# A change to a kernel

A Trainium2 kernel in Tile for eight cores. Each change is traced through the code before it is run; then its result is given, and at the end why.

## The inputs

From the reference program:

~~~python
kernel_name = 'mk_hybrid_d1_jaxref_r8_ff60ff'
~~~

The reference program's inputs, by name, type and shape, before any split over the cores:

~~~text
L0_attn_a_x: bfloat16 [8, 256, 256]
L0_attn_a_q_a_w: bfloat16 [192, 256]
L0_attn_a_q_b_w: bfloat16 [2048, 192]
L0_attn_a_kv_a_w: bfloat16 [128, 256]
L0_attn_a_kv_b_w: bfloat16 [3072, 64]
L0_attn_a_o_w: bfloat16 [256, 2048]
L0_attn_b_wq: bfloat16 [256, 16, 128]
L0_attn_b_wk: bfloat16 [256, 16, 128]
L0_attn_b_wv: bfloat16 [256, 16, 128]
L0_attn_b_wo: bfloat16 [16, 128, 256]
L0_ffn_Wg: bfloat16 [8, 256, 256]
L0_ffn_Wu: bfloat16 [8, 256, 256]
L0_ffn_Wd: bfloat16 [8, 256, 256]
L0_ffn_Wr: bfloat16 [256, 8]
L0_ffn_temperature: bfloat16 [1]
~~~

## The kernel

This version passes the check below.

~~~python
from collections import deque
import numpy as np
import ml_dtypes
from concourse import mybir
import concourse.bass as bass
F = mybir.dt.float32
B = mybir.dt.bfloat16
A = mybir.ActivationFunctionType
O = mybir.AluOpType
E = mybir.EngineType
BF = ml_dtypes.bfloat16
CENTER = 1.0 / np.e
LOWER = 0.5 - np.log(4.0 / 3.0)
def input_shard_spec():
    every = ("core_a", "core_b", "hbm")
    return {"L0_attn_a_x": (every, None, None), "L0_attn_a_o_w": (None, every)}
def _consts():
    ident = np.eye(128, dtype=np.float32)
    perm = np.zeros((128, 384), np.float32)
    for j in range(64):
        perm[j, j] = perm[j, 64 + j] = 1.0
        perm[64 + j, 128 + j] = perm[64 + j, 192 + j] = 1.0
    for i in range(32):
        for base in (256, 320):
            perm[64 + 2 * i + 1, base + 2 * i] = -1.0
            perm[64 + 2 * i, base + 2 * i + 1] = 1.0
    t = np.arange(256, dtype=np.float32)[None, :]
    tha = (1.0 / 10000.0 ** (np.arange(0, 64, 2, dtype=np.float32) / 64)).astype(np.float32)
    anga = tha[(np.arange(128) % 64) // 2][:, None] * t
    thb = np.power(np.float32(10000.0), -np.arange(64, dtype=np.float32) / 64)
    angb = thb[np.arange(128) % 64][:, None] * t
    c0 = np.concatenate([ident, perm], 1).astype(BF)
    c1 = np.concatenate([np.cos(anga), np.sin(anga), np.cos(angb), np.sin(angb), -np.sin(angb)], 1).astype(BF)
    return c0, c1
def kernel(tc, ins, outs):
    nc = tc.nc
    V, S, G, T = nc.vector, nc.scalar, nc.gpsimd, nc.tensor
    out = outs[0]
    c0, c1 = _consts()
    c0d = nc.inline_tensor(c0, name="const_perm")
    c1d = nc.inline_tensor(c1, name="const_rope")
    with tc.sbuf_pool(name="wts", bufs=1) as wp, tc.sbuf_pool(name="acts", bufs=1) as ap_, \
            tc.sbuf_pool(name="work", bufs=4) as wk, tc.sbuf_pool(name="work6", bufs=6) as wk6, tc.sbuf_pool(name="work8", bufs=10) as w8, tc.sbuf_pool(name="work2", bufs=2) as w2p, tc.sbuf_pool(name="small", bufs=4) as sm, tc.psum_pool(name="ps", bufs=8) as pp:
        def ps(shape, dt=F):
            return pp.tile(shape, dt, tag="ps", name="ps")
        def bc(ap, n):
            return ap.unsqueeze(1).to_broadcast([128, n, ap.shape[-1]])
        ow = wp.tile([128, 2, 256], B, name="ow")
        nc.gpsimd.dma_start(out=ow[:], in_=ins["L0_attn_a_o_w"].rearrange("(c p) f -> p c f", p=128))
        kvbv = wp.tile([128, 2, 64], B, name="kvbv")
        pid = nc.gpsimd.partition_id()
        mine_v = ins["L0_attn_a_kv_b_w"].rearrange("(r i j) c -> r j i c", i=2, j=192)[bass.ds(pid, 1), 64:192]
        nc.gpsimd.dma_start(out=kvbv[:], in_=mine_v.rearrange("o j i c -> (o j) i c"))
        x0 = ap_.tile([128, 2, 256], B, name="x0")
        nc.sync.dma_start(out=x0[:], in_=ins["L0_attn_a_x"][0].rearrange("(t p) e -> p t e", p=128))
        C0 = wp.tile([128, 512], B, name="C0")
        nc.scalar.dma_start(out=C0[:], in_=c0d[:, :])
        kva = wp.tile([128, 256], B, name="kva")
        nc.sync.dma_start(out=kva[:], in_=ins["L0_attn_a_kv_a_w"][:, :])
        qa = wp.tile([96, 2, 256], B, name="qa")
        nc.scalar.dma_start(out=qa[:], in_=ins["L0_attn_a_q_a_w"].rearrange("(t p) e -> p t e", p=96))
        kvb = ins["L0_attn_a_kv_b_w"].rearrange("(h j) c -> j h c", j=192)
        bd = wp.tile([128, 16, 128], B, name="bd")
        nc.scalar.dma_start(out=bd[0:64, :, 0:64], in_=kvb[0:64])
        qb = [wp.tile([128, 4, 192], B, name=f"qb{g}") for g in range(4)]
        qbv = ins["L0_attn_a_q_b_w"].rearrange("(h p) r -> p h r", p=128)
        C1 = wp.tile([128, 5, 256], B, name="C1")
        c1v = c1d[:, :].rearrange("p (a t) -> p a t", a=5)
        for g in range(4):
            nc.sync.dma_start(out=qb[g][:], in_=qbv[:, g * 4:(g + 1) * 4, :])
            if g == 0:
                nc.sync.dma_start(out=C1[:, 0:2, :], in_=c1v[:, 0:2, :])
        wr = wp.tile([128, 2, 8], B, name="wr")
        nc.sync.dma_start(out=wr[:], in_=ins["L0_ffn_Wr"].rearrange("(c p) e -> p c e", p=128))
        tmp_t = wp.tile([128, 1], B, name="tmp_t")
        nc.sync.dma_start(out=tmp_t[:], in_=ins["L0_ffn_temperature"][None, :].to_broadcast([128, 1]))
        wg = wp.tile([128, 2, 8, 256], B, name="wg")
        wu = wp.tile([128, 2, 8, 256], B, name="wu")
        wd = wp.tile([128, 2, 8, 256], B, name="wd")
        for e0 in (0, 4):
            for wt, nm in ((wg, "L0_ffn_Wg"), (wu, "L0_ffn_Wu"), (wd, "L0_ffn_Wd")):
                for c in range(2):
                    nc.sync.dma_start(out=wt[:, c, e0:e0 + 4, :],
                                      in_=ins[nm][e0:e0 + 4].rearrange("e (c p) f -> c p e f", p=128)[c])
        nc.sync.dma_start(out=C1[:, 2:5, :], in_=c1v[:, 2:5, :])
        wq = wp.tile([128, 2, 2, 16, 64], B, name="wq")
        wk_ = wp.tile([128, 2, 2, 16, 64], B, name="wk")
        wv = wp.tile([128, 2, 2048], B, name="wv")
        wo = wp.tile([128, 16, 256], B, name="wo")
        for wt, nm in ((wq, "L0_attn_b_wq"), (wk_, "L0_attn_b_wk")):
            src = ins[nm].rearrange("(c p) h (eo d) -> c p eo h d", p=128, eo=2)
            for c in range(2):
                for eo in range(2):
                    nc.sync.dma_start(out=wt[:, c, eo], in_=src[c][:, eo])
        nc.sync.dma_start(out=wv[:], in_=ins["L0_attn_b_wv"].rearrange("(c p) h d -> p c (h d)", p=128))
        nc.sync.dma_start(out=wo[:], in_=ins["L0_attn_b_wo"].rearrange("h p m -> p h m"))
        ident = C0[:, 0:128]
        perm = C0[:, 128:512]
        cosa, sina, cosb = C1[:, 0, :], C1[:, 1, :], C1[:, 2, :]
        sinpm = C1[:, 3:5, :]
        msched = tc.manual_schedule(engines={E.PE, E.Activation, E.DVE, E.Pool})
        msched.__enter__()
        wrm = wp.tile([128, 512], B, name="wrm")
        V.memset(wrm[:], 0.0)
        mhalf = wp.tile([128, 1], F, name="mhalf")
        G.memset(mhalf[:], -0.5)
        V.memset(bd[0:64, :, 64:128], 0.0)
        V.memset(bd[64:128, :, 0:64], 0.0)
        m8c = [wp.tile([128, 8], F, name=f"m8c{i}") for i in range(2)]
        for m in m8c:
            V.memset(m[:], -2.0)
        cbias = wp.tile([128, 1], F, name="cbias")
        V.memset(cbias[:], 0.5 - CENTER)
        dmy = wp.tile([128, 1], F, name="dmy")
        V.memset(dmy[:], 0.0)
        cv = ap_.tile([128, 2, 65], B, name="cv")
        vs = [ap_.tile([128, 16, 129], B, name=f"vs{t}") for t in range(2)]
        wr32 = wp.tile([128, 2, 8], F, name="wr32")
        id32 = wp.tile([128, 128], F, name="id32")
        hrtmp = wp.tile([128, 1], F, name="hrtmp")
        def preload(func):
            S.activation(sm.tile([128, 1], F, name="dmo", tag="dmo")[:], dmy[:], func)
        pw_ = ps([128, 512])
        def warm(n):
            for _ in range(n):
                T.matmul(pw_[:], lhsT=wrm[:, 0:128], rhs=wrm[:], start=True, stop=True)
        bg = deque()
        def tick(n=1):
            for _ in range(n):
                if bg:
                    bg.popleft()()
        def flush():
            while bg:
                tick()
        def ln_ops(xt, xn):
            st = sm.tile([128, 6], F, name="st", tag="st")
            mv = sm.tile([128, 2], F, name="mv", tag="mv")
            rs = sm.tile([128, 1], F, name="rs", tag="rs")
            return [
                lambda: V.bn_stats(st[:], xt),
                lambda: V.bn_aggr(mv[:], st[:]),
                lambda: (V.tensor_scalar(rs[:], mv[:, 1:2], 1e-5, None, op0=O.add),
                         G.tensor_tensor(rs[:], rs[:], mhalf[:], op=O.pow)),
                lambda: V.tensor_scalar(xn[:], xt, mv[:, 0:1], rs[:], op0=O.subtract, op1=O.mult),
            ]
        def lnT(xn, xnT, x32=None):
            pt = ps([128, 2, 128], xn.dtype)
            for c in range(2):
                T.transpose(pt[:, c, :], xn[:, c * 128:(c + 1) * 128], ident if x32 is None else id32[:])
            S.copy(xnT, pt[:])
            if x32 is not None:
                S.copy(x32, pt[:])
        def route_ops(x32, t, wb):
            def tl(nm, n=8):
                return sm.tile([128, n], F, name=nm, tag="r_" + nm)
            th, nd, m1, w0, mx, mr, fb, se = [tl(n) for n in ("th", "nd", "m1", "w0", "mx", "mr", "fb", "se")]
            tt = tl("tt", 16)
            ws, ne, S1 = [tl(n, 1) for n in ("ws", "ne", "S1")]
            w = sm.tile([128, 8], B, name="w", tag="r_w")
            def spread(e0):
                pw = ps([128, 4, 128])
                for j in range(4):
                    T.matmul(pw[:, j, :], lhsT=w[:, e0 + j:e0 + j + 1].to_broadcast([128, 128]), rhs=ident, start=True, stop=True)
                S.copy(wb[:, e0:e0 + 4, :], pw[:])
            def first():
                z = ps([128, 8])
                for c in range(2):
                    T.matmul(z[:], lhsT=x32[:, c, :], rhs=wr32[:, c, :], start=c == 0, stop=c == 1)
                S.activation(th[:], z[:], A.Tanh, scale=hrtmp[:])
            return [
                first,
                lambda: (S.activation(nd[:], th[:], A.Abs, scale=0.5, bias=cbias[:]),
                         V.tensor_scalar(m1[:], th[:], 2.0 * LOWER - 1.0, None, op0=O.is_ge)),
                lambda: (S.activation(tt[:, 0:8], nd[:], A.Tanh, scale=5.0),
                         S.activation(tt[:, 8:16], nd[:], A.Tanh, scale=0.5 / 0.3),
                         V.scalar_tensor_tensor(m1[:], th[:], 0.0, m1[:], op0=O.is_le, op1=O.mult)),
                lambda: V.tensor_scalar(tt[:], tt[:], 1.0, 0.5, op0=O.add, op1=O.mult),
                lambda: V.reciprocal(tt[:], tt[:]),
                lambda: (V.max(mx[:], tt[:, 8:16]),
                         V.scalar_tensor_tensor(w0[:], tt[:, 0:8], 1.0, m1[:], op0=O.subtract, op1=O.mult, accum_out=ws[:])),
                lambda: V.tensor_copy(m8c[t][:, 0:2], mx[:, 0:2]),
                lambda: (V.match_replace(out=mr[:], in_to_replace=m8c[t][:], in_values=tt[:, 8:16], imm_value=1.0),
                         V.tensor_scalar(ne[:], ws[:], 1e-8, None, op0=O.is_lt)),
                lambda: V.tensor_tensor(fb[:], tt[:, 8:16], mr[:], op=O.subtract),
                lambda: V.scalar_tensor_tensor(se[:], fb[:], ne[:], w0[:], op0=O.mult, op1=O.add, accum_out=S1[:]),
                lambda: V.tensor_scalar(S1[:], S1[:], 1e-8, None, op0=O.max),
                lambda: V.reciprocal(S1[:], S1[:]),
                lambda: V.tensor_scalar(w[:], se[:], S1[:], None, op0=O.mult),
            ], (lambda: spread(0), lambda: spread(4))
        def gu(xnT, e, hU, between=lambda: None):
            pg = ps([128, 2, 2, 128])
            for i, wt in enumerate((wg, wu)):
                for f in range(2):
                    for c in range(2):
                        T.matmul(pg[:, i, f, :], lhsT=wt[:, c, e, f * 128:(f + 1) * 128], rhs=xnT[:, c, :], start=c == 0, stop=c == 1)
            sg = wk6.tile([128, 2, 128], B, name="sg", tag="s1")
            S.activation(sg[:], pg[:, 0], A.Silu)
            between()
            V.tensor_tensor(hU[:], pg[:, 1], sg[:], op=O.mult)
        def weigh(en, hT, hU, wb, e):
            en.tensor_tensor(hT[:], hU[:], bc(wb[:, e, :], 2), op=O.mult)
        def down(po, hT, e):
            for f in range(2):
                T.matmul(po[:], lhsT=hT[:, f, :], rhs=wd[:, f, e, :], start=e == 0 and f == 0, stop=e == 7 and f == 1)
        def ffn_plain(xs, xo):
            for t in range(2):
                xn = w2p.tile([128, 256], F, name="xnp", tag="accP0")
                xnT = wk.tile([128, 2, 128], B, name="xnTp", tag="t1")
                x32 = w2p.tile([128, 2, 128], F, name="x32p", tag="accP1")
                wb = wk.tile([128, 8, 128], B, name="wbp", tag="wbp", bufs=1)
                for op in ln_ops(xs[t][:], xn):
                    op()
                lnT(xn, xnT[:], x32[:])
                ops, sp = route_ops(x32, t, wb)
                for op in (*ops, *sp):
                    op()
                po = ps([128, 256])
                for e in range(8):
                    hT = wk.tile([128, 2, 128], B, name="hTp", tag="t2")
                    gu(xnT, e, hT)
                    weigh(V, hT, hT, wb, e)
                    down(po, hT, e)
                V.tensor_tensor(xo[t][:], po[:], xs[t][:], op=O.add)
        def ffn(xs, xo, first, mid, pool_until, lnT1_at, z1_at, s0_at, s1_at, after=None, next_ln=None, fill=0):
            N = 16
            xn = [w2p.tile([128, 256], F, name="xn32", tag="xn32") for _ in range(2)]
            xnT = [w2p.tile([128, 2, 128], B, name="xnT", tag="xnTf") for _ in range(2)]
            x32 = [w2p.tile([128, 2, 128], F, name="x32", tag="x32") for _ in range(2)]
            wb = [w2p.tile([128, 8, 128], B, name="wb", tag="wb") for _ in range(2)]
            hU, hT, po = {}, {}, {}
            first(xn[0])
            lnT(xn[0], xnT[0][:], x32[0][:])
            l1 = ln_ops(xs[1][:], xn[1])
            (r0, s0), (r1, s1) = [route_ops(x32[t], t, wb[t]) for t in range(2)]
            todo_w, todo_d = deque(), deque()
            n = 0
            while n < N or todo_w or todo_d:
                if n == 1:
                    bg.extend(r0)
                if n == lnT1_at:
                    warm(fill)
                    lnT(xn[1], xnT[1][:], x32[1][:])
                if n == z1_at:
                    bg.extend(r1)
                if n == s1_at:
                    flush()
                    for f in s1:
                        f()
                if n == s0_at:
                    for f in s0:
                        f()
                nd = len(todo_d)
                for _ in range(2 if n < 12 else 3):
                    if not todo_w or n <= (s0_at if todo_w[0] < 8 else s1_at - 1):
                        break
                    m = todo_w.popleft()
                    hT[m] = wk.tile([128, 2, 128], B, name="hT", tag="s3")
                    weigh(G if m % 2 == 0 and m < pool_until else V, hT[m], hU.pop(m), wb[m // 8], m % 8)
                    todo_d.append(m)
                mid(n, l1)
                if n < N:
                    hU[n] = w8.tile([128, 2, 128], B, name="hU", tag="s2")
                    todo_w.append(n)
                    gu(xnT[n // 8], n % 8, hU[n], lambda: tick(1))
                    if n == N - 1 and after is not None:
                        preload(after)
                for _ in range(min(2 if n < 12 else 3, nd)):
                    m = todo_d.popleft()
                    t, e = divmod(m, 8)
                    if e == 0:
                        po[t] = ps([128, 256])
                    down(po[t], hT.pop(m), e)
                    if e == 7:
                        V.tensor_tensor(xo[t][:], po[t][:], xs[t][:], op=O.add)
                        if t == 0 and next_ln is not None:
                            bg.extendleft(([*next_ln[:3], *[lambda: None] * 2, next_ln[3]])[::-1])
                            tick(2)
                    tick(1)
                tick(2)
                n += 1
            flush()
        warm(6)
        xnA = [w2p.tile([128, 256], B, name="xnb", tag="xnb") for t in range(2)]
        la, lb = [ln_ops(x0[:, t, :], xnA[t]) for t in range(2)]
        la[0](); lb[0](); la[1](); lb[1](); la[2](); lb[2]()
        V.tensor_copy(bd[64:128, :, 64:128], ident[64:128, 64:128].unsqueeze(1).to_broadcast([64, 16, 64]))
        la[3](); lb[3]()
        G.memset(cv[:, :, 64:65], 1.0)
        for t in range(2):
            G.memset(vs[t][:, :, 128:129], 1.0)
        qaT = wp.tile([128, 2, 256], B, name="qaT")
        kw = wp.tile([128, 2, 384], B, name="kw")
        for c in range(2):
            pk = ps([128, 384])
            T.matmul(pk[:], lhsT=kva[:, c * 128:(c + 1) * 128], rhs=perm, start=True, stop=True)
            S.copy(kw[:, c, :], pk[:])
        pt = ps([128, 2, 192], B)
        for c in range(2):
            for t in range(2):
                T.transpose(pt[:, c, t * 96:(t + 1) * 96], qa[:, t, c * 128:(c + 1) * 128], ident[0:96, 0:96])
        S.copy(qaT[:, :, 0:192], pt[:])
        S.copy(qaT[:, :, 192:256], pt[:, :, 128:192])
        wvo = wp.tile([128, 8, 256], B, name="wvo")
        def prep_wvo():
            po = ps([128, 2, 256], B)
            for i in range(2):
                for c in range(2):
                    T.transpose(po[:, i, c * 128:(c + 1) * 128], ow[:, c, i * 128:(i + 1) * 128], ident)
            owT = wp.tile([128, 2, 256], B, name="owT")
            V.tensor_copy(owT[:], po[:])
            yield
            pw = ps([128, 256])
            for i in range(2):
                T.matmul(pw[64 * i:64 * i + 64, :], lhsT=kvbv[:, i, :], rhs=owT[:, i, :], start=True, stop=True)
            wm = wp.tile([128, 256], B, name="wm")
            S.copy(wm[:], pw[:])
            with tc.collective(replica_groups=[list(range(8))], shared_outs=[wvo[:]], sems=1) as cc:
                cc.remote_dma_broadcast_einops(wvo[:], wm[:], remote_sem=cc.sems[0], repeat="R p f -> S p R f")
                cc.wait_inc(cc.sems[0], 16, acquire=[wvo[:]])
            yield
        share = prep_wvo()
        next(share)
        xnTa = ap_.tile([128, 2, 256], B, name="xnTa")
        for t in range(2):
            lnT(xnA[t], xnTa[:, :, t * 128:(t + 1) * 128])
        w2a = [wp.tile([128, 2, 4, 64], B, name=f"w2a{g}") for g in range(4)]
        w2b = [wp.tile([128, 4, 64], B, name=f"w2b{g}") for g in range(4)]
        def w2prep(*gs):
            for g in gs:
                pa = ps([128, 4, 2, 64])
                for j in range(4):
                    T.matmul(pa[:, j], lhsT=qb[g][:, j, 0:128], rhs=bd[:, 4 * g + j, :], start=True, stop=True)
                S.copy(w2a[g][:].rearrange("p k h d -> p h k d"), pa[:])
            for g in gs:
                pb = ps([128, 4, 64])
                for j in range(4):
                    for k in range(2):
                        T.matmul(pb[64 * k:64 * k + 64, j], lhsT=qb[g][:, j, 128:192], rhs=bd[:, 4 * g + j, 64 * k:64 * k + 64], start=True, stop=True)
                V.tensor_copy(w2b[g][:], pb[:])
        pq = ps([128, 2, 256])
        for m in range(2):
            for c in range(2):
                T.matmul(pq[:, m, :], lhsT=qaT[:, c, m * 128:(m + 1) * 128], rhs=xnTa[:, c, :], start=c == 0, stop=c == 1)
        xq = ap_.tile([128, 2, 256], B, name="xq")
        S.copy(xq[:], pq[:])
        w2prep(0)
        next(share)
        pkk = ps([128, 2, 256])
        pkc = ps([128, 512])
        for m in range(2):
            for c in range(2):
                T.matmul(pkk[:, m, :], lhsT=kw[:, c, (m + 1) * 128:(m + 2) * 128], rhs=xnTa[:, c, :], start=c == 0, stop=c == 1)
        for c in range(2):
            T.matmul(pkc[:, 0:256], lhsT=kw[:, c, 0:128], rhs=xnTa[:, c, :], start=c == 0, stop=c == 1)
        for t in range(2):
            for c in range(2):
                T.matmul(pkc[:, 256 + t * 64:256 + (t + 1) * 64], lhsT=xnTa[:, c, t * 128:(t + 1) * 128], rhs=kw[:, c, 0:64], start=c == 0, stop=c == 1)
        kc = ap_.tile([128, 256], B, name="kc")
        k1 = ap_.tile([128, 256], B, name="k1")
        k2 = ap_.tile([128, 256], B, name="k2")
        kt_ = ap_.tile([128, 4, 256], B, name="kt")
        V.tensor_tensor(kt_[:, 0:2, :], pkk[:], bc(cosa, 2), op=O.mult)
        V.tensor_tensor(kt_[:, 2:4, :], pkk[:], bc(sina, 2), op=O.mult)
        S.copy(kc[:], pkc[:, 0:256])
        S.copy(cv[:, :, 0:64], pkc[:, 256:384].rearrange("p (t c) -> p t c", t=2))
        V.tensor_tensor(k1[:], kt_[:, 0, :], kt_[:, 3, :], op=O.add)
        V.tensor_tensor(k2[:], kt_[:, 2, :], kt_[:, 1, :], op=O.subtract)
        pta, on, oTa, ptb, onb, oTb = [], [], [], [], [], []
        def alloc_a():
            pta[:] = [[ap_.tile([128, 2, 2, 128], B, name=f"pta{t}_{i}", tag=f"pt{8 * t + i}") for i in range(8)] for t in range(2)]
            on[:] = [ap_.tile([128, 16, 64], B, name=f"ona{t}", tag=f"on{t}") for t in range(2)]
            oTa[:] = [ap_.tile([128, 8, 128], B, name=f"oTa{t}", tag=f"oT{t}") for t in range(2)]
        def alloc_b():
            ptb[:] = [[ap_.tile([128, 2, 128 * (t + 1)], B, name=f"ptb{t}_{i}", tag=f"pt{8 * t + i}") for i in range(8)] for t in range(2)]
            onb[:] = [ap_.tile([128, 16, 128], B, name=f"onb{t}", tag=f"on{t}") for t in range(2)]
            oTb[:] = [ap_.tile([128, 16, 128], B, name=f"oTb{t}", tag=f"oT{t}") for t in range(2)]
        alloc_a()
        recA = ap_.tile([128, 2, 16], F, name="recA")
        qs = {}
        def a_q(*gs):
            pcr = {g: (ps([128, 2, 256]), ps([128, 2, 256])) for g in gs}
            for g in gs:
                pc, pr = pcr[g]
                for j in range(2):
                    T.matmul(pc[:, j], lhsT=w2a[g][:, 0, 2 * j:2 * j + 2, :], rhs=xq[:, 0, :], start=j == 0, stop=False)
                    T.matmul(pr[:, j], lhsT=w2a[g][:, 1, 2 * j:2 * j + 2, :], rhs=xq[:, 0, :], start=j == 0, stop=False)
            for g in gs:
                pc, pr = pcr[g]
                for j in range(2):
                    T.matmul(pc[:, j], lhsT=w2b[g][0:64, 2 * j:2 * j + 2, :], rhs=xq[0:64, 1, :], start=False, stop=j == 1)
                    T.matmul(pr[:, j], lhsT=w2b[g][64:128, 2 * j:2 * j + 2, :], rhs=xq[64:128, 1, :], start=False, stop=j == 1)
                qc = wk.tile([128, 2, 256], B, name="qc", tag="t1")
                q1 = wk.tile([128, 2, 256], B, name="q1", tag="t2")
                q2 = wk.tile([128, 2, 256], B, name="q2", tag="t3")
                S.copy(qc[:], pc[:])
                V.tensor_tensor(q1[:], pr[:], bc(cosa, 2), op=O.mult)
                V.tensor_tensor(q2[:], pr[:], bc(sina, 2), op=O.mult)
                qs[g] = (qc, q1, q2)
        def a_pt(t, h, kt):
            return pta[t][2 * (h // 4) + h % 2][:, (h % 4) // 2, kt, :]
        def a_s(t, j):
            sc = [ps([128, 2, 2, 128]) for _ in range(2)]
            for a in range(2):
                for k in range(2):
                    for n, (kk, qq) in enumerate(zip((kc, k1, k2), qs[j])):
                        for h in range(2):
                            r = slice(64 * h, 64 * h + 64)
                            T.matmul(sc[h][:, a, k, :], lhsT=kk[r, k * 128:(k + 1) * 128], rhs=qq[r, a, t * 128:(t + 1) * 128], start=n == 0, stop=n == 2)
            for h in range(2):
                S.activation(pta[t][2 * j + h][:], sc[h][:], A.Exp)
        def a_av(t, j):
            po = ps([128, 4, 65])
            for i in range(4):
                for k in range(2):
                    T.matmul(po[:, i, :], lhsT=a_pt(t, 4 * j + i, k), rhs=cv[:, k, :], start=k == 0, stop=k == 1)
            rc = recA[:, t, 4 * j:4 * j + 4]
            V.reciprocal(rc, po[:, :, 64])
            V.tensor_tensor(on[t][:, 4 * j:4 * j + 4, :], po[:, :, 0:64], rc.unsqueeze(2).to_broadcast([128, 4, 64]), op=O.mult)
        def a_T(t, p0, np_):
            pt = ps([128, np_, 128], B)
            for j in range(np_):
                p = p0 + j
                T.transpose(pt[:, j, :], on[t][:, 2 * p:2 * p + 2, :], ident)
            (V.tensor_copy if t == 0 else S.copy)(oTa[t][:, p0:p0 + np_, :], pt[:])
        po_a = {}
        def a_o(t, p0, np_, xin, xo):
            if p0 == 0:
                po_a[t] = ps([128, 256])
            for p in range(p0, p0 + np_):
                T.matmul(po_a[t][:], lhsT=oTa[t][:, p, :], rhs=wvo[:, p, :], start=p == 0, stop=p == 7)
            if p0 + np_ == 8:
                V.tensor_tensor(xo[:], po_a[t][:], xin, op=O.add)
        def xt(nm, dt=F):
            return [ap_.tile([128, 256], dt, name=f"{nm}_{t}") for t in range(2)]
        x1, x2, x3, mine = xt("x1"), xt("x2"), xt("x3"), xt("mine", B)
        def a_to(t, j):
            a_o(t, 2 * j, 2, x0[:, t, :], x1[t])
        w2prep(1)
        a_q(0)
        w2prep(2, 3)
        a_q(1)
        a_s(0, 0)
        a_q(2)
        a_s(0, 1)
        a_av(0, 0)
        a_q(3)
        a_s(0, 2)
        a_av(0, 1)
        a_T(0, 0, 2)
        a_s(0, 3)
        a_s(1, 0)
        a_av(0, 2)
        a_T(0, 2, 2)
        a_av(0, 3)
        a_to(0, 0)
        V.tensor_copy(id32[:], ident)
        V.tensor_copy(wr32[:], wr[:])
        V.reciprocal(hrtmp[:], tmp_t[:])
        V.tensor_scalar(hrtmp[:], hrtmp[:], 0.5, None, op0=O.mult)
        a_s(1, 1)
        a_T(0, 4, 2)
        a_T(0, 6, 2)
        a_s(1, 2)
        a_to(0, 1)
        a_av(1, 0)
        a_to(0, 2)
        a_s(1, 3)
        preload(A.Silu)
        a_to(0, 3)
        a_T(1, 0, 2)
        def first1(xn):
            ops = ln_ops(x1[0][:], xn)
            for f in ops[:3]:
                f()
            a_av(1, 1)
            warm(3)
            ops[3]()
            a_av(1, 2)
            a_T(1, 2, 2)
            warm(1)
        cnt = wp.tile([128, 4], F, name="cnt")
        ones = wp.tile([128, 1], F, name="ones")
        V.memset(ones[:], 1.0)
        flag = wp.tile([1, 1], mybir.dt.int32, name="flag")
        def in_range(i, r):
            n = r.shape[1]
            ge = sm.tile([128, 32], F, name="ge", tag="ge")
            V.tensor_scalar(ge[:, 0:n], r, 1e-20, None, op0=O.is_ge)
            V.scalar_tensor_tensor(ge[:, 0:n], r, 1e20, ge[:, 0:n], op0=O.is_le, op1=O.mult, accum_out=cnt[:, i:i + 1])
        def find_flag():
            pf = ps([128, 1])
            for i in range(3):
                T.matmul(pf[0:1, :], lhsT=cnt[:, i:i + 1], rhs=ones[:], start=i == 0, stop=i == 2)
            V.tensor_scalar(flag[:], pf[0:1, :], 8191.5, None, op0=O.is_lt)
        xnB = [w2p.tile([128, 256], B, name="xnb", tag="xnb") for t in range(2)]
        xnTb = [ap_.tile([128, 2, 128], B, name=f"xnTb{t}") for t in range(2)]
        def mid1(n, l1):
            if n == 0:
                a_to(1, 0)
                a_av(1, 3)
                a_T(1, 4, 2)
            if n == 1:
                a_to(1, 1)
                a_T(1, 6, 2)
                a_to(1, 2)
            if n == 2:
                a_to(1, 3)
                for f in l1[:3]:
                    f()
            if n == 3:
                l1[3]()
            if n == 16:
                in_range(0, recA[:].rearrange("p a b -> p (a b)"))
            if n == 16:
                flush()
                lnT(xnB[0], xnTb[0][:])
            if n in (16, 17):
                b_step(n - 16)
        alloc_b()
        recB = ap_.tile([128, 2, 16], F, name="recB")
        qk2 = [ap_.tile([128, 2, 2, 2, 256], B, name=f"qk{i}", tag=f"big{i}") for i in range(4)]
        qk = [qk2[p // 2][:, p % 2] for p in range(8)]
        def b_qk(p, t, pool_add):
            ts = slice(t * 128, (t + 1) * 128)
            pe = ps([128, 2, 2, 128])
            for i, wt in enumerate((wq, wk_)):
                for eo in range(2):
                    for c in range(2):
                        T.matmul(pe[:, i, eo, :], lhsT=wt[:, c, eo, 2 * p:2 * p + 2, :], rhs=xnTb[t][:, c, :], start=c == 0, stop=c == 1)
            qe = wk.tile([128, 4, 128], B, name="qe", tag="t1")
            ca = wk.tile([128, 2, 2, 128], B, name="ca", tag="t2")
            sb_ = wk.tile([128, 2, 2, 128], B, name="sb_", tag="t3")
            S.copy(qe[:], pe[:].rearrange("p a b t -> p (a b) t"))
            def mul():
                V.tensor_tensor(ca[:].rearrange("p a b t -> p (a b) t"), qe[:], bc(cosb[:, ts], 4), op=O.mult)
                V.tensor_tensor(sb_[:], qe[:].rearrange("p (a b) t -> p a b t", a=2), sinpm[:, :, ts].unsqueeze(1).to_broadcast([128, 2, 2, 128]), op=O.mult)
            def add():
                (G if pool_add else V).tensor_tensor(qk[p][:, :, :, ts], ca[:], sb_[:, :, ::-1, :], op=O.add)
            return mul, add
        def b_v(t, g):
            pv = ps([128, 512])
            for c in range(2):
                T.matmul(pv[:], lhsT=xnTb[t][:, c, :], rhs=wv[:, c, g * 512:(g + 1) * 512], start=c == 0, stop=c == 1)
            S.copy(vs[t][:, 4 * g:4 * g + 4, 0:128], pv[:].rearrange("p (h d) -> p h d", h=4))
        def b_pt(t, h, kt):
            return ptb[t][2 * (h // 4) + h % 2][:, (h % 4) // 2, kt * 128:(kt + 1) * 128]
        def b_s(t, j):
            sc = [ps([128, 2, t + 1, 128]) for _ in range(2)]
            for a in range(2):
                for kt in range(t + 1):
                    for eo in range(2):
                        for h in range(2):
                            r = slice(64 * h, 64 * h + 64)
                            T.matmul(sc[h][:, a, kt, :], lhsT=qk[2 * j + a][r, 1, eo, kt * 128:(kt + 1) * 128],
                                     rhs=qk[2 * j + a][r, 0, eo, t * 128:(t + 1) * 128], start=eo == 0, stop=eo == 1)
            for h in range(2):
                pt = ptb[t][2 * j + h]
                S.activation(pt[:], sc[h][:].rearrange("p a k q -> p a (k q)"), A.Exp, scale=1.0 / 128.0)
                dg = pt[:, :, t * 128:(t + 1) * 128]
                G.affine_select(dg, dg, pattern=[[0, 2], [1, 128]], compare_op=O.is_ge, fill=0.0, base=0, channel_multiplier=-1)
        def b_av(t, p):
            po = ps([128, 2, 129])
            for i in range(2):
                for kt in range(t + 1):
                    T.matmul(po[:, i, :], lhsT=b_pt(t, 2 * p + i, kt), rhs=vs[kt][:, 2 * p + i, :], start=kt == 0, stop=kt == t)
            rc = recB[:, t, 2 * p:2 * p + 2]
            V.reciprocal(rc, po[:, :, 128])
            return lambda: V.tensor_tensor(onb[t][:, 2 * p:2 * p + 2, :], po[:, :, 0:128], rc.unsqueeze(2).to_broadcast([128, 2, 128]), op=O.mult)
        def b_T(t, h0, nh):
            pT = ps([128, nh, 128], B)
            for j in range(nh):
                T.transpose(pT[:, j, :], onb[t][:, h0 + j, :], ident)
            S.copy(oTb[t][:, h0:h0 + nh, :], pT[:])
        po_b = {}
        def b_o(t, h0, nh):
            if h0 == 0:
                po_b[t] = ps([128, 256])
            for h in range(h0, h0 + nh):
                T.matmul(po_b[t][:], lhsT=oTb[t][:, h, :], rhs=wo[:, h, :], start=h == 0, stop=h == 15)
            if h0 + nh == 16:
                V.tensor_tensor(x3[t][:], po_b[t][:], x2[t][:], op=O.add)
        adds = deque()
        def b_step(n):
            late = []
            if n == 6:
                flush()
                lnT(xnB[1], xnTb[1][:])
            if n < 16:
                mul, add = b_qk(n % 8, n // 8, n % 2 == 0)
            for t in range(2):
                m = n - 8 * t
                if 4 <= m <= 10 and m % 2 == 0:
                    b_s(t, (m - 4) // 2)
                if 6 <= m <= 13:
                    late.append(b_av(t, m - 6))
                if m in (9, 11, 13, 14):
                    b_T(t, 4 * ((m - 8) // 2), 4)
                if m in (10, 12, 14, 15):
                    b_o(t, 4 * ((m - 9) // 2), 4)
            if n < 16 and n % 2 == 1:
                b_v(n // 8, (n % 8) // 2)
            tick(1)
            if adds:
                adds.popleft()()
            if n < 16:
                mul()
                adds.append(add)
            for f in late:
                f()
            tick(1)
        ffn(x1, x2, first1, mid1, 14, 7, 7, 8, 13, A.Exp, ln_ops(x2[0][:], xnB[0]))
        bg.extend(ln_ops(x2[1][:], xnB[1]))
        for n in range(2, 17):
            b_step(n)
        def first2(xn):
            ops = ln_ops(x3[0][:], xn)
            for f in ops[:3]:
                f()
            b_step(17)
            ops[3]()
            b_step(18)
            preload(A.Silu)
            b_step(19)
        def mid2(n, l1):
            if n < 5:
                b_step(20 + n)
            if n == 2:
                in_range(1, recB[:, 0, :])
            if n == 4:
                for f in l1[:3]:
                    f()
            if n == 5:
                l1[3]()
            if n == 6:
                in_range(2, recB[:, 1, :])
            if n == 9:
                find_flag()
        def softmax_T(sc, dst, t, scale, causal):
            sf = w2p.tile([128, 256], F, name="sf", tag="es")
            V.tensor_scalar(sf[:], sc, scale, None, op0=O.mult)
            if causal:
                G.affine_select(sf[:], sf[:], pattern=[[-1, 256]], compare_op=O.is_ge, fill=-1e30, base=t * 128, channel_multiplier=1)
            nm = sm.tile([128, 1], F, name="nm", tag="st")
            V.tensor_reduce(nm[:], sf[:], axis=mybir.AxisListType.X, op=O.max)
            V.tensor_scalar(nm[:], nm[:], -1.0, None, op0=O.mult)
            pe = w2p.tile([128, 256], B, name="pe", tag="xnb")
            S.activation(pe[:], sf[:], A.Exp, bias=nm[:])
            for k in range(2):
                if dst(k) is not None:
                    pt = ps([128, 128], B)
                    T.transpose(pt[:], pe[:, k * 128:(k + 1) * 128], ident)
                    V.tensor_copy(dst(k), pt[:])
        def with_max():
            alloc_a()
            for h16 in range(16):
                j, a, h = h16 // 4, (h16 % 4) // 2, h16 % 2
                if h16 % 4 == 0:
                    a_q(j)
                r = slice(64 * h, 64 * h + 64)
                for t in range(2):
                    sc = ps([128, 256])
                    for n, (kk, qq) in enumerate(zip((kc, k1, k2), qs[j])):
                        T.matmul(sc[:], lhsT=qq[r, a, t * 128:(t + 1) * 128], rhs=kk[r, :], start=n == 0, stop=n == 2)
                    softmax_T(sc[:], lambda k: a_pt(t, h16, k), t, 1.0, False)
            for t in range(2):
                for j in range(4):
                    a_av(t, j)
                a_T(t, 0, 4)
                a_T(t, 4, 4)
                for j in range(4):
                    a_to(t, j)
            ffn_plain(x1, x2)
            alloc_b()
            xnB = [w2p.tile([128, 256], B, name="xnb", tag="xnb") for t in range(2)]
            for t in range(2):
                for op in ln_ops(x2[t][:], xnB[t]):
                    op()
                lnT(xnB[t], xnTb[t][:])
                for p in range(8):
                    mul, add = b_qk(p, t, False)
                    mul()
                    add()
                for g in range(4):
                    b_v(t, g)
            for h in range(16):
                p, r = h // 2, slice(64 * (h % 2), 64 * (h % 2) + 64)
                for t in range(2):
                    ts = slice(t * 128, (t + 1) * 128)
                    sc = ps([128, 256])
                    for eo in range(2):
                        T.matmul(sc[:], lhsT=qk[p][r, 0, eo, ts], rhs=qk[p][r, 1, eo, :], start=eo == 0, stop=eo == 1)
                    softmax_T(sc[:], lambda k: b_pt(t, h, k) if k <= t else None, t, 1.0 / 128.0, True)
            for t in range(2):
                for p in range(8):
                    b_av(t, p)()
                b_T(t, 0, 8)
                b_T(t, 8, 8)
                b_o(t, 0, 8)
                b_o(t, 8, 8)
        ffn(x3, mine, first2, mid2, 8, 8, 8, 6, 13, fill=2)
        msched.__exit__(None, None, None)
        rv = nc.values_load(flag[0:1, 0:1], engines=[E.PE, E.Activation, E.DVE, E.Pool, E.SP], min_val=0, max_val=1)
        with tc.If(rv != 0, preferred_fallthrough_block=False):
            with tc.For_i(0, 1, iteration_sync="reg_based"):
                with_max()
                ffn_plain(x3, mine)
        every = [ap_.tile([128, 8, 256], B, name=f"every{t}", tag=f"big{t}") for t in range(2)]
        parts = [(0, slice(0, 128)), (1, slice(0, 64)), (1, slice(64, 128))]
        with tc.collective(replica_groups=[list(range(8))], shared_outs=[every[0][:], every[1][:]], sems=3) as cc:
            for i, (t, p) in enumerate(parts):
                cc.remote_dma_broadcast_einops(every[t][p], mine[t][p], remote_sem=cc.sems[i], repeat="R p f -> S p R f")
            for i, (t, p) in enumerate(parts):
                cc.wait_inc(cc.sems[i], 16, acquire=[every[t][p]])
        for t, p in parts:
            nc.sync.dma_start(out=out.rearrange("r (t p) e -> t p r e", p=128)[t][p], in_=every[t][p])
~~~

## The check

Each version is built for the chip and then run in the instruction-level simulator with its race detector on. The run must end, and the outputs must be finite and agree with the reference within bounds. A version can fail by a data race, a semaphore race, a deadlock, NaN or inf, wrong values, a read of memory that it has not written, or a refusal by the build. The simulator fills memory that was never written with NaN and refuses most reads of bytes that still belong to an earlier tile. Tile gives a tile its slot at its first write; tiles of one tag take their slots in the order in which the code first writes them, while other ready work may be reordered; a deadlock over slots is found when the kernel is built. The race detector takes semaphore waits and drains, with what follows from them, as order. Queue order serves between TensorE's matmuls and transposes, except in the row-tile case below; on another engine it does not order a compute instruction's write after an earlier compute instruction's read, whatever the distance. It also counts as data races, when nothing orders them, two engines on one PSUM bank and 32-partition quadrant, reads included; two matmuls from different row tiles of one tiling mode into one bank and quadrant; and two Pool instructions in which different Q7 cores both read or both write the same 16 partitions, the cores being counted from each operand's start partition. A wait on an engine's compute instruction covers its earlier compute instructions. Most reads of SBUF or PSUM bytes last written under another tensor's name are refused, padding included.

## Change 1, to the kernel above

~~~diff
--- before.py
+++ after.py
@@ -187,6 +187,46 @@
                 lambda: V.reciprocal(S1[:], S1[:]),
                 lambda: V.tensor_scalar(w[:], se[:], S1[:], None, op0=O.mult),
             ], (lambda: spread(0), lambda: spread(4))
+        def route_both(x32, wb):
+            def tl(nm, *n):
+                return sm.tile([128, *n], F, name=nm, tag="b_" + nm, bufs=1)
+            th, nd, m1, w0, mx, mr, fb, se = [tl(n, 2, 8) for n in ("th", "nd", "m1", "w0", "mx", "mr", "fb", "se")]
+            tt = tl("tt", 2, 2, 8)
+            ws, ne, S1 = [tl(n, 2) for n in ("ws", "ne", "S1")]
+            w = sm.tile([128, 2, 8], B, name="w", tag="b_w", bufs=1)
+            def spread(t, e0):
+                pw = ps([128, 4, 128])
+                for j in range(4):
+                    T.matmul(pw[:, j, :], lhsT=w[:, t, e0 + j:e0 + j + 1].to_broadcast([128, 128]), rhs=ident, start=True, stop=True)
+                S.copy(wb[t][:, e0:e0 + 4, :], pw[:])
+            def first():
+                z = ps([128, 2, 8])
+                for t in range(2):
+                    for c in range(2):
+                        T.matmul(z[:, t, :], lhsT=x32[t][:, c, :], rhs=wr32[:, c, :], start=c == 0, stop=c == 1)
+                S.activation(th[:], z[:], A.Tanh, scale=hrtmp[:])
+            def both(f):
+                return lambda: (f(0), f(1))
+            return [
+                first,
+                lambda: (S.activation(nd[:], th[:], A.Abs, scale=0.5, bias=cbias[:]),
+                         V.tensor_scalar(m1[:], th[:], 2.0 * LOWER - 1.0, None, op0=O.is_ge)),
+                lambda: (S.activation(tt[:, 0], nd[:], A.Tanh, scale=5.0),
+                         S.activation(tt[:, 1], nd[:], A.Tanh, scale=0.5 / 0.3),
+                         V.scalar_tensor_tensor(m1[:], th[:], 0.0, m1[:], op0=O.is_le, op1=O.mult)),
+                lambda: V.tensor_scalar(tt[:], tt[:], 1.0, 0.5, op0=O.add, op1=O.mult),
+                lambda: V.reciprocal(tt[:], tt[:]),
+                both(lambda t: V.max(mx[:, t, :], tt[:, 1, t, :])),
+                both(lambda t: V.scalar_tensor_tensor(w0[:, t, :], tt[:, 0, t, :], 1.0, m1[:, t, :], op0=O.subtract, op1=O.mult, accum_out=ws[:, t:t + 1])),
+                both(lambda t: V.tensor_copy(m8c[t][:, 0:2], mx[:, t, 0:2])),
+                both(lambda t: V.match_replace(out=mr[:, t, :], in_to_replace=m8c[t][:], in_values=tt[:, 1, t, :], imm_value=1.0)),
+                lambda: (V.tensor_scalar(ne[:], ws[:], 1e-8, None, op0=O.is_lt),
+                         V.tensor_tensor(fb[:], tt[:, 1], mr[:], op=O.subtract)),
+                both(lambda t: V.scalar_tensor_tensor(se[:, t, :], fb[:, t, :], ne[:, t:t + 1], w0[:, t, :], op0=O.mult, op1=O.add, accum_out=S1[:, t:t + 1])),
+                lambda: V.tensor_scalar(S1[:], S1[:], 1e-8, None, op0=O.max),
+                lambda: V.reciprocal(S1[:], S1[:]),
+                lambda: V.tensor_tensor(w[:], se[:], S1[:].unsqueeze(2).to_broadcast([128, 2, 8]), op=O.mult),
+            ], [(lambda t=t: spread(t, 0), lambda t=t: spread(t, 4)) for t in (0, 1)]
         def gu(xnT, e, hU, between=lambda: None):
             pg = ps([128, 2, 2, 128])
             for i, wt in enumerate((wg, wu)):
@@ -221,7 +261,7 @@
                     weigh(V, hT, hT, wb, e)
                     down(po, hT, e)
                 V.tensor_tensor(xo[t][:], po[:], xs[t][:], op=O.add)
-        def ffn(xs, xo, first, mid, pool_until, lnT1_at, z1_at, s0_at, s1_at, after=None, next_ln=None, fill=0):
+        def ffn(xs, xo, first, mid, pool_until, lnT1_at, z1_at, s0_at, s1_at, after=None, next_ln=None, fill=0, joint=False):
             N = 16
             xn = [w2p.tile([128, 256], F, name="xn32", tag="xn32") for _ in range(2)]
             xnT = [w2p.tile([128, 2, 128], B, name="xnT", tag="xnTf") for _ in range(2)]
@@ -231,7 +271,11 @@
             first(xn[0])
             lnT(xn[0], xnT[0][:], x32[0][:])
             l1 = ln_ops(xs[1][:], xn[1])
-            (r0, s0), (r1, s1) = [route_ops(x32[t], t, wb[t]) for t in range(2)]
+            if joint:
+                r1, (s0, s1) = route_both(x32, wb)
+                r0 = []
+            else:
+                (r0, s0), (r1, s1) = [route_ops(x32[t], t, wb[t]) for t in range(2)]
             todo_w, todo_d = deque(), deque()
             n = 0
             while n < N or todo_w or todo_d:
@@ -242,12 +286,14 @@
                     lnT(xn[1], xnT[1][:], x32[1][:])
                 if n == z1_at:
                     bg.extend(r1)
+                if n == s0_at:
+                    if joint:
+                        flush()
+                    for f in s0:
+                        f()
                 if n == s1_at:
                     flush()
                     for f in s1:
-                        f()
-                if n == s0_at:
-                    for f in s0:
                         f()
                 nd = len(todo_d)
                 for _ in range(2 if n < 12 else 3):
@@ -608,7 +654,7 @@
             for f in late:
                 f()
             tick(1)
-        ffn(x1, x2, first1, mid1, 14, 7, 7, 8, 13, A.Exp, ln_ops(x2[0][:], xnB[0]))
+        ffn(x1, x2, first1, mid1, 16, 6, 6, 12, 13, A.Exp, ln_ops(x2[0][:], xnB[0]), joint=True)
         bg.extend(ln_ops(x2[1][:], xnB[1]))
         for n in range(2, 17):
             b_step(n)
~~~

### Trace

1. The diff, hunk by hunk.
- `route_both` is new: single-slot tags `b_*` in pool `sm`, tiles of [128,2,8], [128,2,2,8] and [128,2]; one PSUM tile `z` [128,2,8], one PSUM tile `pw` per spread; writes to `m8c[0]`, `m8c[1]`, `wb[0]`, `wb[1]`.
- `ffn` gains `joint=False`.
- With `joint`, `r0 = []` and `r1` holds the steps for both token tiles.
- The `s0_at` block moves ahead of the `s1_at` block and flushes first when joint.
- The first `ffn` call changes `pool_until` 14 to 16, `lnT1_at` and `z1_at` 7 to 6, `s0_at` 8 to 12; `s1_at` stays 13. Pool `w8` (tag `s2`, `bufs=10`), tag `s3` (4 slots) and the `ps` tag (8 slots) see a new use pattern.

2. `route_both` operands. `z` is 16 fp32 per partition, within one bank. For t=0 the group start, accumulate runs to its end before t=1 starts, so the second `start=True` clears bits of a finished group only; the Trainium skill's PSUM page says bits are cleared, not data. The t=0 values survive for the Tanh. That closes.

3. Are the new reads written first? `x32[0]` is written by `lnT(xn[0], ...)` before the loop. `x32[1]` is written by `lnT(xn[1], ...)` at n=6, and `bg.extend(r1)` follows in the same trip, so `first` runs later, in `between()` of `gu`. `xn[1]` is written by `l1[3]` at n=3. `wr32`, `id32` and `hrtmp` are written before `ffn`. Closed.

4. Shapes. `tt[:, 0]` and `tt[:, 1]` are [128,2,8], matching `nd`, `fb` and `mr`. `w0`, `se` and their `accum_out` slices `ws[:, t:t+1]`, `S1[:, t:t+1]` are taken per t, so each accumulator gets only its own eight experts. `V.max` and `match_replace` are also per t over 8 elements. `S1[:].unsqueeze(2).to_broadcast([128, 2, 8])` agrees with `se`. All operands are SBUF on VectorE and start at partition 0, so no two inputs lie in different quadrants. The arithmetic equals that of `route_ops`. The SBUF growth is well under 2 KiB.

5. `m8c`: columns 0:2 are rewritten by the joint steps, columns 2:8 keep -2.0 from the memset. Closed by `V.tensor_copy(m8c[t][:, 0:2], mx[:, t, 0:2])`.

6. Swapped blocks. The second `ffn` call uses `s0_at=6`, `s1_at=13`; the two are different trips, so the order within a trip does not matter, and `joint` is false there. Closed.

7. Timing of the joint steps. `r1` has 14 entries: `first`, Abs, Tanh, `tensor_scalar`, reciprocal, max, `w0`, copy, `match_replace`, `ne`/`fb`, `se`, max, reciprocal, `w`. Each trip without downs ticks once inside `gu` and twice at the end.
- n=6: entries 0, 1, 2.
- n=7: 3, 4, 5.
- n=8: 6, 7, 8.
- n=9: 9, 10, 11.
- n=10: entry 12 in `between()`, then the `hU[10]` multiply, then entry 13 (`w`).
The flush at n=12 finds the queue empty; the spreads then run.

8. The weighing gate: `if not todo_w or n <= (s0_at if todo_w[0] < 8 else s1_at - 1): break`. For `todo_w[0]` = 0 the break holds for n <= 12. The first `weigh` therefore stands at n=13. Until then every trip runs `hU[n] = w8.tile(..., tag="s2")` and `gu(...)` ends in `V.tensor_tensor(hU, pg[:, 1], sg[:], op=O.mult)`, the first write of that tile.

9. Can ten slots hold this? First writes by trip: n=0 takes slot 1 of 10, n=5 takes slot 6, n=9 takes slot 10. At n=10 the write of `hU[10]` needs a released slot. The oldest tile is `hU[0]`, whose only reader is `weigh(..., hU.pop(0), ...)`, placed at n=13. Trips 10, 11 and 12 thus ask for three tiles beyond the pool. Before the change the gate was n <= 8: `hU[0]` to `hU[8]` made nine tiles, and at n=9 two weighings stood before the write of `hU[9]`, so ten slots sufficed.

10. Could `weigh(0)` run ahead of `hU[10]` anyway? It is on GpSimd (`m % 2 == 0 and m < pool_until`), so DVE need not execute it. It reads `wb[0][:, 0, :]`, written by `S.copy` after the spread matmuls, which read `w`. `w` is entry 13 on VectorE, and by step 7 it stands behind the `hU[10]` multiply. The code sits within `tc.manual_schedule(engines={E.PE, E.Activation, E.DVE, E.Pool})`, whose definition is left out; its name and engine set say that these engines keep the written order. With that order the cycle is: `hU[10]` write on VectorE waits for `weigh(0)` on Pool; that waits for `wb[0]` from ScalarE; that waits for PE's spread; that waits for `w` on VectorE, which is queued behind the `hU[10]` write. The VectorE queue is strict FIFO by the Trainium skill's PSUM page, so the cycle does not resolve at run time.

11. Would an earlier `w` help? A second blockage stands by itself: `hU[11]` needs the slot of `hU[1]`, and `weigh(1)` is on VectorE at n=13, behind the `hU[11]` write at n=11 in the same queue. That one does not depend on the tick count at all.

12. Could the scheduler reorder out of it? On pure data dependence `w`, the spreads and `weigh(0)` do not need `hU[10]`, so a free scheduler could move them ahead. That only applies if the written order on VectorE were not kept, and the manual schedule speaks against it. This is the one doubt.

13. Other places. Tag `s3`: from n=13 up to three weighings per trip and up to `min(3, nd)` downs, with `nd` taken before the weighings. At n=13 there are 3 live; at n=14 three more are requested before the downs of that trip, so up to 6 `hT` against 4 slots. The first write of `hT[4]` needs `down` of `hT[0]`, which stands later on PE, after the `gu` matmuls of n=14. Those need only `xnT`, the weights `wg` and `wu`, and PSUM slots. In the passing code trips n>=12 have the same limits of 3 and 3, and Pool or VectorE waits there for PE. With odd m on VectorE the `hU[14]` multiply stands behind such a write, but PE can still reach the downs, as a `pg` bank is free. No certain cycle there, and it is met later than step 9.

14. Finding. The routing arithmetic is sound; the fault is in the new `s0_at=12` against `bufs=10`. No race or wrong value is reached first, since the wait over slots is found when the kernel is built. The forecast is a deadlock over tag `s2` at trip 10 of the first `ffn`, with only the unseen meaning of the manual schedule left as doubt.

Verdict before the run: it deadlocks (chance of passing: 5 in 100).

### Result

The version deadlocked.

~~~text
concourse.bass_interp.DeadlockException: Deadlock detected!
Tile hU_1078 (needed by I-1091, InstTensorTensor from kernel.py::239) is waiting for a slot of tag 's2' of pool 'work8' (bufs=10); all of that tag's slots are held by hU_1000, hU_1024, hU_1041, hU_1060, hU_901, hU_922, hU_942, hU_956, hU_969, hU_982.
If the tiles on a line above must be live at the same time, raise bufs= for their tag or give some of them another tag.
Core 0, ins I-1092, InstTensorTensor from kernel.py::228 deadlocked waiting for instruction I-1091, InstTensorTensor from kernel.py::239 to start in instruction I-1092
Core 0, ins I-1105, InstTensorTensor from kernel.py::239 deadlocked waiting for instruction I-1091, InstTensorTensor from kernel.py::239 to start in instruction I-1105
Core 0, ins I-1105, InstTensorTensor from kernel.py::239 deadlocked waiting for instruction I-1092, InstTensorTensor from kernel.py::228 to start in instruction I-1105
Core 0, ins I-1107, InstMatmult from kernel.py::200 deadlocked waiting for instruction I-1092, InstTensorTensor from kernel.py::228 to complete in instruction I-1107
Core 0, ins I-1108, InstMatmult from kernel.py::200 deadlocked waiting for instruction I-1092, InstTensorTensor from kernel.py::228 to complete in instruction I-1108
Core 0, ins I-1108, InstMatmult from kernel.py::200 deadlocked waiting for instruction I-1107, InstMatmult from kernel.py::200 to start in instruction I-1108
Core 0, ins I-1109, InstMatmult from kernel.py::200 deadlocked waiting for instruction I-1107, InstMatmult from kernel.py::200 to start in instruction I-1109
Core 0, ins I-1110, InstMatmult from kernel.py::200 deadlocked waiting for
~~~

## Trying a fix

Steps 8 to 10 found this fault. The message names it: `hU_1078`, needed by I-1091, lacks a slot of tag 's2' in 'work8' with ten held, and I-1092, likely the `w` write, waits behind it. Moving `s0_at` from 12 to 9 puts two weighings before `hU[10]` and completes `x2[0]` before trip 16's `lnT(xnB[0], ...)`.

~~~diff
--- before.py
+++ after.py
@@ -655,5 +655,5 @@
                 f()
             tick(1)
-        ffn(x1, x2, first1, mid1, 16, 6, 6, 12, 13, A.Exp, ln_ops(x2[0][:], xnB[0]), joint=True)
+        ffn(x1, x2, first1, mid1, 16, 6, 6, 9, 13, A.Exp, ln_ops(x2[0][:], xnB[0]), joint=True)
         bg.extend(ln_ops(x2[1][:], xnB[1]))
         for n in range(2, 17):
~~~

Trip 9 flushes the last five routing entries and spreads before `hU[9]` takes slot ten; trip 10 weighs 0 and 1 before `hU[10]`. Down 7 stands at trip 14, so `xnB[0]` is written before trip 16 reads it; raising only `bufs` would leave down 7 after that read. The risk is tag `s3` with four slots: weighings 6, 8, 9, 11, 12 and 14 wait for a down of their own trip, which PE reaches without them. No space is added. Chance of passing: 90 in 100.

The patched version passed the check.

The run confirms that ten slots of tag `s2` and four of `s3` suffice with `s0_at` 9; the patched version was not run on a chip. The patch cures the fault and keeps the joint routing, but gives up the late spread: five routing entries are flushed at trip 9. That raising `bufs` alone would read `xnB[0]` too early follows from the code and was not run; that way would need a later `lnT(xnB[0], ...)` as well, and a later `b_step(0)`, which reads `xnTb[0]`.

## Why change 1 failed

A tile's first write waits for a slot, and only `weigh` frees an `hU`. On an engine that keeps the written order, neither that `weigh` nor anything it depends on may be queued behind the waiting write. The code gives the slots and the gate, the message the start order. Before the change, `s0_at` 8 protected these lines: nine tiles were written, then two were weighed before the tenth. The build refuses the order, so no chip meets it.

On a chip. The build stops while the instructions are being ordered, so no program exists and nothing reaches a chip.

The trace in hindsight. The forecast was right, and steps 7 to 10 decided it. Step 10 rested on the left-out definition of `tc.manual_schedule`; the message's "to start" waits bear out that VectorE kept the written order, which answers the doubt in step 12. Step 11's second blockage was not reached, as the build stopped earlier; in the patched version `weigh(1)` stands at trip 10, before the `hU[11]` write. Step 13's review of tag `s3` is borne out only for the patched version's order, which passed with four slots. The trace did not follow the late weighings to down 7: with `s0_at` 12 it stands at trip 16, after `mid1` has called `lnT(xnB[0], ...)`. No run reached that.

To carry over. When a change delays the last use of a pooled tile in a manually ordered pipeline, count the tiles written before that use in program order against `bufs`, and check whether that use, or anything it depends on, is queued behind the write that would wait for the slot. Then follow the delay on to later readers placed at fixed trips.
